# A change to a kernel

A Trainium2 kernel in Tile for eight cores. Each change is traced through the code before it is run; then its result is given, and at the end why.

## The inputs

From the reference program:

~~~python
kernel_name = 'mk_adj_resnorm_d1_adj_r2_d9d0b1'
_drawn_inputs = setup_float32
def setup_float32(seed: int=0):
    np.random.seed(seed)
    _w = jnp.asarray
    def _rec_inputs():
        import jax
        import jax.numpy as jnp
        _gk = jax.random.key(0)
        x = -0.0005207 + 1.001 * jax.random.normal(jax.random.fold_in(_gk, 1), (8192, 128), jnp.float32)
        _a = jax.random.bernoulli(jax.random.fold_in(_gk, 2), 0.000488281, (8192, 8192))
        _a = jnp.logical_or(_a, jnp.swapaxes(_a, -1, -2))
        _a = jnp.logical_or(_a, jnp.eye(8192, dtype=bool))
        _af = _a.astype(jnp.float32)
        adj = _af
        return (x, adj)
    x, adj = _rec_inputs()
    def _L0_gnn_setup():
        import jax, jax.numpy as jnp
        import numpy as np
        NEG_INF = -9000000000000000.0
        NEG_SLOPE = 0.2
        key = jax.random.key(0)
        k1, k2, k3, k4 = jax.random.split(key, 4)
        N, d_in, d_out = (4096, 128, 128)
        x = jax.random.normal(k1, (N, d_in), dtype=jnp.float32)
        adj = jax.random.randint(k2, (N, N), 0, 2).astype(jnp.float32)
        W = jax.random.normal(k3, (d_in, d_out), dtype=jnp.float32) * (1.0 / np.sqrt(d_in))
        a = jax.random.normal(k4, (2 * d_out,), dtype=jnp.float32) * (1.0 / np.sqrt(2 * d_out))
        return {'x': x, 'adj': adj, 'W': W, 'a': a}
    _L0_gnn_all = _L0_gnn_setup()
    _L0_gnn_in = {k: v for k, v in _L0_gnn_all.items() if k in ('W', 'a')}
    del _L0_gnn_all
    return {'x': x, 'adj': adj, 'L0_gnn_W': _L0_gnn_in['W'], 'L0_gnn_a': _L0_gnn_in['a']}
def setup_float32(seed=0):
    import zlib
    import numpy as np
    out = dict(_drawn_inputs(seed))
    spreads = {}
    factors = {}
    for name, (base, spread) in spreads.items():
        noise = np.random.default_rng([zlib.crc32(name.encode()), seed]).standard_normal(out[name].shape)
        drawn = base * np.exp(spread * noise) if base else spread * noise
        out[name] = jnp.asarray(drawn.astype(out[name].dtype))
    for name, factor in factors.items():
        out[name] = (out[name] * factor).astype(out[name].dtype)
    return out
def setup_inputs():
    return {k: jnp.asarray(v).astype(jnp.bfloat16) for k, v in setup_float32(0).items()}
~~~

## The kernel

This version passes the check below.

~~~python
from concourse import bass, mybir
from concourse.libnrt import PhysicalAddress, get_dma_mask_from_physical, logical_to_physical_core_id
BF = mybir.dt.bfloat16
F32 = mybir.dt.float32
Alu = mybir.AluOpType
Act = mybir.ActivationFunctionType
AX = mybir.AxisListType
ENG = mybir.EngineType
D = 128
R = 1024
RT = R // 128
U = 32
NP = 4
PC = 2
NO = RT // PC
LIM = 40.0
LOGK = -40.0
RCLAMP = 2.718281828 ** (0.8 * LIM + 0.5 + LOGK)
def input_shard_spec():
    return {"adj": (("core_a", "core_b", "hbm"), None), "x": (("core_a", "core_b", "hbm"), None)}
def kernel(tc, ins, outs):
    nc = tc.nc
    x, adj, W, a = ins["x"], ins["adj"], ins["L0_gnn_W"], ins["L0_gnn_a"]
    out = outs[0]
    SYNC = mybir.DependencyInfo(mybir.DependencyClass.Sync, mybir.DependencyReason.DATA)
    POOL_UNITS = {u for u in range(U - 4) if u % 10 in (1, 3, 5, 7)}
    NBUF = 20
    with (
        tc.sbuf_pool(name="const", bufs=1) as cp,
        tc.sbuf_pool(name="adjp", bufs=NBUF) as ap_,
        tc.sbuf_pool(name="work", bufs=3) as wp,
        tc.psum_pool(name="psum", bufs=1) as pp,
        tc.manual_schedule(),
    ):
        def const(name, shape, dtype=F32):
            return cp.tile(shape, dtype, name=name)
        x_own = const("x_own", [128, RT, D], BF)
        w_sb = const("w_sb", [128, D], BF)
        a_sb = const("a_sb", [128, 2, D], BF)
        ident = const("ident", [128, 128], BF)
        ident_f = const("ident_f", [128, 128])
        zero = const("zero", [128, 512], BF)
        mhalf = const("mhalf", [128, PC])
        logk = const("logk", [128, 1])
        prod = const("prod", [128, 2, D])
        wa = const("wa", [128, 2])
        wa4 = const("wa4", [128, 4], BF)
        wlo = const("wlo", [128, 2])
        wsb = const("wsb", [128, 2, 128], BF)
        wmean = const("wmean", [128, 1])
        wc = const("wc", [128, D], BF)
        xT = const("xT", [128, 2, 2, 64, 4], BF)
        xTn = xT[:].rearrange("d a h q t -> d (a h q t)").rearrange("d (n m) -> d n m", n=RT)
        xTo = xT[:].rearrange("d a h q t -> d a t (h q)")
        xw_own = const("xw_own", [128, RT, D], BF)
        xw = const("xw", [128, NP, 8, 2, D], BF)
        t_own = const("t_own", [128, RT])
        c_own = const("c_own", [128, RT])
        tcol = const("tcol", [128, 8, RT])
        s_own = const("s_own", [128, RT])
        ts0 = const("ts0", [128, RT, 4])
        rb = const("rb", [128, 2, 2, 256], BF)
        b_col = const("b_col", [128, 8, RT])
        adjd = const("adjd", [128, RT], BF)
        ro = const("ro", [128, RT])
        bo = const("bo", [128, RT])
        nod = const("nod", [128, RT])
        dfix = const("dfix", [128, RT])
        dg = const("dg", [128, RT, 128], BF)
        rec = const("rec", [128, D + 1])
        every = const("every", [128, 8, RT, D], BF)
        y_all = const("y_all", [128, RT, D], BF)
        xc = const("xc", [128, RT, D])
        xs = const("xs", [128, RT])
        xm = const("xm", [128, RT])
        zs = const("zs", [128, RT, 2, 64])
        v = const("v", [128, RT, D])
        vj = const("vj", [128, PC, D], BF)
        ss = const("ss", [128, RT])
        rstd = const("rstd", [128, RT])
        rs = const("rs", [128, RT])
        nc.sync.dma_start(out=x_own[:].rearrange("p (a t) d -> p a t d", a=2), in_=x[:, :].rearrange("(a p t) d -> p a t d", a=2, t=4))
        nc.scalar.dma_start(out=w_sb[:], in_=W[:, :])
        nc.sync.dma_start(out=a_sb[:], in_=a[:].rearrange("(o k d) -> o k d", o=1, k=2).to_broadcast([128, 2, D]))
        adj_v = adj[:, :].rearrange("(a p t) (r k j) -> p a t k r j", a=2, t=4, r=8, k=NP)
        adj_t = []
        def load_adj(after=None):
            u = len(adj_t)
            at = ap_.tile([128, 4, 2, 256], BF, name="at")
            k, r = u % 16 // 4, u % 4 * 2
            ld = nc.sync.dma_start(out=at[:], in_=adj_v[:, u // 16, :, k, r:r + 2, :])
            if after is not None:
                tc.add_manual_dep(ld.ins, after.ins.name, SYNC, reason="behind the exchange")
            adj_t.append(at)
        for _ in range(3):
            load_adj()
        pid = nc.sync.partition_id()
        nc.gpsimd.memset(ident[:], 1.0)
        nc.gpsimd.affine_select(out=ident[:], in_=ident[:], pattern=[[-1, 128]], compare_op=Alu.is_equal,
                                fill=0.0, base=0, channel_multiplier=1)
        nc.vector.memset(zero[:], 0.0)
        nc.vector.memset(logk[:], LOGK)
        nc.vector.memset(mhalf[:], -0.5)
        nc.vector.tensor_copy(ident_f[:], ident[:])
        zT = pp.tile([128, 2, 512], F32, name="zT")
        sc = zT[:, 0, 0:RT * 4].rearrange("p (n k) -> p n k", k=4)
        for _ in range(6):
            nc.tensor.matmul(zT[:, 1, :], zero[:, 0:128], zero[:], start=True, stop=True)
        nc.vector.tensor_tensor(prod[:], a_sb[:], w_sb[:].rearrange("p (o d) -> p o d", o=1).to_broadcast([128, 2, D]),
                                Alu.mult)
        nc.vector.tensor_reduce(out=wa[:], in_=prod[:], axis=AX.X, op=Alu.add)
        nc.vector.tensor_copy(wa4[:, 0:2], wa[:])
        nc.vector.tensor_tensor(wlo[:], wa[:], wa4[:, 0:2], Alu.subtract)
        nc.vector.tensor_copy(wa4[:, 2:4], wlo[:])
        pt = pp.tile([128, 2, 8, 128], BF, name="pta", bufs=3)
        for h in range(2):
            for k in range(4):
                nc.tensor.transpose(pt[:, h, k, :], x_own[:, h * 4 + k, :], ident[:])
        nc.vector.tensor_copy(xTo[:, 0], pt[:, 0, 0:4])
        nc.scalar.copy(xTo[:, 1], pt[:, 1, 0:4])
        for n in range(RT):
            nc.tensor.matmul(sc[:, n, :], xTn[:, n], wa4[:], start=True, stop=True)
        for k in range(2):
            nc.vector.tensor_scalar(wsb[:, k, :], zero[:, 0:128], wa4[:, 2 * k:2 * k + 1], None, Alu.add)
        nc.vector.tensor_reduce(out=wmean[:], in_=w_sb[:], axis=AX.X, op=Alu.add)
        nc.vector.tensor_copy(ts0[:], sc)
        t_inst = nc.vector.tensor_tensor(t_own[:], ts0[:, :, 1], ts0[:, :, 3], Alu.add)
        nc.vector.tensor_scalar(wmean[:], wmean[:], -1.0 / D, None, Alu.mult)
        nc.vector.tensor_scalar(wc[:], w_sb[:], wmean[:], None, Alu.add)
        nc.scalar.activation(c_own[:], t_own[:], Act.Exp, scale=0.2)
        sbc = pp.tile([128, 2, 512], F32, name="pta", bufs=3)
        for al in range(2):
            for h in range(2):
                for k in range(2):
                    nc.tensor.matmul(sbc[:, al, h * 256:(h + 1) * 256], wsb[:, k, :],
                                     xT[:, al, h].rearrange("d q t -> d t q"),
                                     start=k == 0, stop=k == 1)
        pw = pp.tile([128, 2, 4, D], F32, name="pta", bufs=3)
        for n in range(RT):
            nc.tensor.matmul(pw[:, n // 4, n % 4, :], xTn[:, n], wc[:], start=True, stop=True)
        nc.vector.tensor_copy(xw_own[:, :, D - 1], c_own[:])
        def evac_xw(n):
            src, dst, c = pw[:, n // 4, n % 4, 0:D - 1], xw_own[:, n, 0:D - 1], c_own[:, n:n + 1]
            if n % 2:
                return nc.vector.tensor_scalar(dst, src, c, None, Alu.mult)
            return nc.scalar.activation(dst, src, Act.Copy, scale=c)
        evac_xw(0)
        e_inst = evac_xw(1)
        ccm = tc.collective(replica_groups=[list(range(8))], shared_outs=[tcol[:], xw[:], every[:]], sems=1 + NP + NO)
        cc = ccm.__enter__()
        inc = cc.remote_dma_broadcast_einops(tcol[:], t_own[:], remote_sem=cc.sems[0], repeat="R p f -> S p R f")
        def send_xw(k):
            inc = cc.remote_dma_broadcast_einops(
                xw[:, k].rearrange("p r e d -> p r (e d)"), xw_own[:, 2 * k:2 * k + 2, :].rearrange("p n d -> p (n d)"),
                remote_sem=cc.sems[1 + k], repeat="R p f -> S p R f")
            cc.wait_inc(cc.sems[1 + k], inc, acquire=[xw[:, k]])
        send_xw(0)
        cc.wait_inc(cc.sems[0], inc, acquire=[tcol[:]])
        for al in range(2):
            rba = rb[:, al].rearrange("p h f -> p (h f)")
            nc.scalar.activation(rba, sbc[:, al, :], Act.Exp, bias=logk[:], scale=-0.8)
            nc.vector.tensor_scalar(rba, rba, RCLAMP, None, Alu.min)
            if al == 0:
                nc.scalar.activation(b_col[:], tcol[:], Act.Exp, bias=logk[:], scale=0.8)
        for n in range(2, RT):
            evac_xw(n)
        nc.gpsimd.tensor_copy(rec[:, 0:D - 1], ident_f[:, 0:D - 1])
        nc.gpsimd.tensor_scalar(rec[:, D - 1:D], ident_f[:, D - 1:D], 1.0, None, Alu.subtract)
        nc.gpsimd.tensor_copy(rec[:, D:D + 1], ident_f[:, D - 1:D])
        jobs = [
            lambda: nc.vector.tensor_tensor(s_own[:], ts0[:, :, 0], ts0[:, :, 2], Alu.add),
            lambda: nc.scalar.activation(ro[:], s_own[:], Act.Exp, bias=logk[:], scale=-0.8),
            lambda: nc.scalar.activation(bo[:], t_own[:], Act.Exp, bias=logk[:], scale=0.8),
            lambda: nc.vector.tensor_scalar(ro[:], ro[:], RCLAMP, None, Alu.min),
            lambda: nc.vector.tensor_scalar(nod[:], adjd[:], 0.0, None, Alu.is_le),
            lambda: nc.vector.tensor_tensor(bo[:], bo[:], ro[:], Alu.max),
            lambda: nc.vector.tensor_tensor(dfix[:], bo[:], nod[:], Alu.mult),
        ]
        for n in range(RT):
            jobs.append(lambda n=n: nc.scalar.activation(dg[:, n, :], ident[:], Act.Copy, scale=dfix[:, n:n + 1]))
        for t in range(RT):
            jobs.append(lambda t=t: nc.scalar.activation(xc[:, t, :], x_own[:, t, :], Act.Copy, accum_out=xs[:, t:t + 1]))
        jobs.append(lambda: nc.scalar.mul(xm[:], xs[:], -1.0 / D))
        for t in range(RT):
            jobs.append(lambda t=t: nc.scalar.activation(xc[:, t, :], x_own[:, t, :], Act.Identity, bias=xm[:, t:t + 1]))
        pts, pTs, gts = {}, {}, {}
        def tile_of(u, e):
            return u % 16 // 4, u % 4 * 2 + e // 2, e % 2
        def stage_tr(u):
            at = adj_t[u]
            pt = pp.tile([128, 2, 4, 4, 64], BF, name="pta", bufs=3)
            for e in range(4):
                for t in range(4):
                    for h in range(2):
                        q = slice(h * 64, (h + 1) * 64)
                        nc.tensor.transpose(pt[:, h, e, t, :], at[q, t, e // 2, e % 2 * 128:e % 2 * 128 + 128], ident[q, q])
            pts[u] = pt
        def stage_g(u):
            gt = wp.tile([128, 2, 4, 256], BF, name="gt", bufs=4)
            for e in range(4):
                k, r, e2 = tile_of(u, e)
                n = 2 * k + e2
                nc.vector.tensor_scalar(gt[:, :, e, :], rb[:, u // 16], b_col[:, r, n:n + 1], None, Alu.max)
            gts[u] = gt
        def stage_ew(u):
            pT = wp.tile([128, 2, 4, 256], BF, name="pT", bufs=8)
            f = lambda ap: ap.rearrange("p h e r -> p (h e r)")
            pin = pts[u][:].rearrange("p h e t q -> p (h e t q)")
            if u in POOL_UNITS:
                av = wp.tile([128, 2048], BF, name="av", bufs=2)
                nc.scalar.activation(av[:], pin, Act.Sign)
                last = nc.gpsimd.tensor_tensor(f(pT[:]), av[:], f(gts[u][:]), Alu.mult)
            else:
                last = nc.vector.tensor_tensor(f(pT[:]), pin, f(gts[u][:]), Alu.min)
            pTs[u] = pT
            return last
        done = [0, 0]
        def stage_mm(u):
            al = u // 16
            for e in range(4):
                k, r, e2 = tile_of(u, e)
                nc.tensor.matmul(zT[:, al, :], xw[:, k, r, e2, :], pTs[u][:, :, e, :],
                                 start=(not done[al] and e == 0), stop=(done[al] == 15 and e == 3))
            done[al] += 1
            if done[al] == (12 if al == 0 else 4):
                for n in range(4 * al, 4 * al + 4):
                    h, q0 = n % 4 // 2, n % 2 * 32
                    z = zT[:, al, h * 256:(h + 1) * 256].rearrange("d (t q) -> d t q", q=64)
                    nc.tensor.matmul(
                        z[:, :, q0:q0 + 32], xw_own[:, n, :], dg[:, n, :].rearrange("k (q t) -> k t q", t=4),
                        start=False, stop=False, skip_group_check=True)
        out_v = out[:, :].rearrange("(r a p t) d -> p a r t d", r=8, a=2, t=4)
        def evac_z(al):
            t4 = slice(al * 4, al * 4 + 4)
            zv = zT[:, al, :].rearrange("p (h t q) -> p h t q", h=2, q=64)
            nc.scalar.copy(zs[:, t4, 0, :], zv[:, 0])
            nc.vector.tensor_copy(zs[:, t4, 1, :], zv[:, 1])
        def residual(c):
            ph = pp.tile([128, PC, 512], F32, name="pta", bufs=3)
            for k in range(PC):
                t = c * PC + k
                nc.tensor.matmul(ph[:, k, 0:D + 1], zs[:, t, :, :].rearrange("p h q -> p (h q)"), rec[:], start=True, stop=True)
            nc.vector.reciprocal(rs[:, c * PC:(c + 1) * PC], ph[:, :, D])
            for k in range(PC):
                t = c * PC + k
                nc.vector.scalar_tensor_tensor(v[:, t, :], ph[:, k, 0:D], rs[:, t:t + 1], xc[:, t, :], Alu.mult, Alu.add)
                nc.scalar.activation(vj[:, k, :], v[:, t, :], Act.Square, accum_out=ss[:, t:t + 1])
        def finish(c):
            ts_ = slice(c * PC, (c + 1) * PC)
            nc.gpsimd.tensor_scalar(rstd[:, ts_], ss[:, ts_], 1.0 / D, 1e-5, Alu.mult, Alu.add)
            nc.gpsimd.tensor_tensor(rstd[:, ts_], rstd[:, ts_], mhalf[:], Alu.pow)
            for k in range(PC):
                t = c * PC + k
                nc.vector.tensor_scalar(y_all[:, t, :], v[:, t, :], rstd[:, t:t + 1], None, Alu.mult)
        def to_rank0(cs):
            for arm in tc.SwitchCoreId([ENG.Pool, ENG.SP]):
                rank = arm.logical % 8
                first = arm.logical - rank
                node = arm.node_id_4
                dst = logical_to_physical_core_id(first, node)
                for c in cs:
                    ts_ = slice(c * PC, (c + 1) * PC)
                    al, t0 = c * PC // 4, c * PC % 4
                    sem = cc.sems[1 + NP + c]
                    if rank:
                        pa = PhysicalAddress.from_phys(dst, node_id=node)
                        cc.remote_dma(every[:, rank, ts_, :], y_all[:, ts_, :], remote_sem=sem, pid=pa.pnc, routing_id=pa.rid,
                                      dma_engine_mask=get_dma_mask_from_physical(int(arm) % 128, dst))
                    else:
                        inc = sum(bin(get_dma_mask_from_physical(logical_to_physical_core_id(first + r, node), dst)).count("1")
                                  for r in range(1, 8))
                        cc.wait_inc(sem, inc, acquire=[every[:, 1:8, ts_, :]])
                        nc.sync.dma_start(out=out_v[:, al, 0, t0:t0 + PC, :], in_=y_all[:, ts_, :])
                        nc.sync.dma_start(out=out_v[:, al, 1:8, t0:t0 + PC, :], in_=every[:, 1:8, ts_, :])
        load_adj(after=e_inst)
        nc.sync.dma_start(
            out=adjd[:], in_=adj[:, :].flatten()[bass.ds(pid * R, R, 8 * R + 1)].rearrange("(n p) -> p n", n=RT))
        for _ in range(2):
            load_adj()
        pieces = {1: 1, 3: 2, 5: 3}
        half = [lambda: evac_z(0), lambda: residual(0), lambda: residual(1), lambda: finish(0), lambda: finish(1)]
        sched = {}
        for u in range(U):
            sched.setdefault(u // 2 + (3 if u in POOL_UNITS else 1), []).append(u)
        for b in range(U // 2 + 3):
            us = [u for u in (2 * b, 2 * b + 1) if u < U]
            for u in us:
                stage_tr(u)
            for u in sorted(us, key=lambda u: u not in POOL_UNITS):
                stage_g(u)
            for u in sorted(us, key=lambda u: u not in POOL_UNITS):
                last = stage_ew(u)
                if u in pieces:
                    send_xw(pieces[u])
                    if u != 1:
                        load_adj(after=last)
                elif u == 0:
                    load_adj(after=last)
            while len(adj_t) < min(U, [10, 14, U][min(b, 2)], 2 * b + 2 + NBUF):
                load_adj()
            if b >= 2:
                for _ in range(min(3, len(jobs))):
                    jobs.pop(0)()
            for u in sched.get(b, []):
                stage_mm(u)
            if done[0] == 16 and half:
                half.pop(0)()
                if not half:
                    to_rank0([0, 1])
        evac_z(1)
        residual(2)
        residual(3)
        finish(2)
        to_rank0([2])
        finish(3)
        to_rank0([3])
        ccm.__exit__(None, None, None)
~~~

## The check

Each version is built for the chip and then run in the instruction-level simulator with its race detector on. The run must end, and the outputs must be finite and agree with the reference within bounds. A version can fail by a data race, a semaphore race, a deadlock, NaN or inf, wrong values, a read of memory that it has not written, or a refusal by the build. The simulator fills memory that was never written with NaN and refuses most reads of bytes that still belong to an earlier tile. Tile gives a tile its slot at its first write; tiles of one tag take their slots in the order in which the code first writes them, while other ready work may be reordered; a deadlock over slots is found when the kernel is built.

## Change 1, to the kernel above

~~~diff
--- before.py
+++ after.py
@@ -23,8 +23,9 @@
     x, adj, W, a = ins["x"], ins["adj"], ins["L0_gnn_W"], ins["L0_gnn_a"]
     out = outs[0]
     SYNC = mybir.DependencyInfo(mybir.DependencyClass.Sync, mybir.DependencyReason.DATA)
-    POOL_UNITS = {u for u in range(U - 4) if u % 10 in (1, 3, 5, 7)}
-    NBUF = 20
+    POOL_UNITS = {0, 2, 5, 7, 9, 12, 16, 18, 20, 23, 25, 27}
+    ACT_G = {9, 12, 18, 20, 23, 25}
+    NBUF = 18
     with (
         tc.sbuf_pool(name="const", bufs=1) as cp,
         tc.sbuf_pool(name="adjp", bufs=NBUF) as ap_,
@@ -61,6 +62,7 @@
         ts0 = const("ts0", [128, RT, 4])
         rb = const("rb", [128, 2, 2, 256], BF)
         b_col = const("b_col", [128, 8, RT])
+        nb_col = const("nb_col", [128, 8, RT])
         adjd = const("adjd", [128, RT], BF)
         ro = const("ro", [128, RT])
         bo = const("bo", [128, RT])
@@ -164,6 +166,7 @@
                 nc.scalar.activation(b_col[:], tcol[:], Act.Exp, bias=logk[:], scale=0.8)
         for n in range(2, RT):
             evac_xw(n)
+        nc.scalar.mul(nb_col[:], b_col[:], -1.0)
         nc.gpsimd.tensor_copy(rec[:, 0:D - 1], ident_f[:, 0:D - 1])
         nc.gpsimd.tensor_scalar(rec[:, D - 1:D], ident_f[:, D - 1:D], 1.0, None, Alu.subtract)
         nc.gpsimd.tensor_copy(rec[:, D:D + 1], ident_f[:, D - 1:D])
@@ -196,12 +199,24 @@
                         nc.tensor.transpose(pt[:, h, e, t, :], at[q, t, e // 2, e % 2 * 128:e % 2 * 128 + 128], ident[q, q])
             pts[u] = pt
         def stage_g(u):
+            if u in ACT_G:
+                return
             gt = wp.tile([128, 2, 4, 256], BF, name="gt", bufs=4)
             for e in range(4):
                 k, r, e2 = tile_of(u, e)
                 n = 2 * k + e2
                 nc.vector.tensor_scalar(gt[:, :, e, :], rb[:, u // 16], b_col[:, r, n:n + 1], None, Alu.max)
             gts[u] = gt
+        def act_g(u):
+            gt = gts[u] = wp.tile([128, 2, 4, 256], BF, name="gta", bufs=2)
+            for e in range(4):
+                k, r, e2 = tile_of(u, e)
+                n = 2 * k + e2
+                yield lambda e=e, r=r, n=n: dif.append(wp.tile([128, 2, 256], F32, name="dif", bufs=2)) or nc.scalar.activation(
+                    dif[-1][:], rb[:, u // 16], Act.Relu, bias=nb_col[:, r, n:n + 1])
+                yield lambda e=e, r=r, n=n: nc.scalar.activation(
+                    gt[:, :, e, :], dif[-1][:], Act.Identity, bias=b_col[:, r, n:n + 1])
+        dif = []
         def stage_ew(u):
             pT = wp.tile([128, 2, 4, 256], BF, name="pT", bufs=8)
             f = lambda ap: ap.rearrange("p h e r -> p (h e r)")
@@ -245,10 +260,11 @@
                 t = c * PC + k
                 nc.vector.scalar_tensor_tensor(v[:, t, :], ph[:, k, 0:D], rs[:, t:t + 1], xc[:, t, :], Alu.mult, Alu.add)
                 nc.scalar.activation(vj[:, k, :], v[:, t, :], Act.Square, accum_out=ss[:, t:t + 1])
-        def finish(c):
+        def scale(c):
             ts_ = slice(c * PC, (c + 1) * PC)
             nc.gpsimd.tensor_scalar(rstd[:, ts_], ss[:, ts_], 1.0 / D, 1e-5, Alu.mult, Alu.add)
             nc.gpsimd.tensor_tensor(rstd[:, ts_], rstd[:, ts_], mhalf[:], Alu.pow)
+        def finish(c):
             for k in range(PC):
                 t = c * PC + k
                 nc.vector.tensor_scalar(y_all[:, t, :], v[:, t, :], rstd[:, t:t + 1], None, Alu.mult)
@@ -277,39 +293,52 @@
             out=adjd[:], in_=adj[:, :].flatten()[bass.ds(pid * R, R, 8 * R + 1)].rearrange("(n p) -> p n", n=RT))
         for _ in range(2):
             load_adj()
-        pieces = {1: 1, 3: 2, 5: 3}
-        half = [lambda: evac_z(0), lambda: residual(0), lambda: residual(1), lambda: finish(0), lambda: finish(1)]
+        pieces = {0: 1, 2: 2, 5: 3}
+        half = [lambda: evac_z(0), lambda: residual(0), lambda: (residual(1), scale(0)), lambda: scale(1),
+                lambda: finish(0), lambda: (finish(1), to_rank0([0, 1]))]
         sched = {}
+        gjobs = []
         for u in range(U):
             sched.setdefault(u // 2 + (3 if u in POOL_UNITS else 1), []).append(u)
         for b in range(U // 2 + 3):
             us = [u for u in (2 * b, 2 * b + 1) if u < U]
             for u in us:
                 stage_tr(u)
+                while gjobs and gjobs[0][0] <= u:
+                    for job in gjobs.pop(0)[1]:
+                        job()
             for u in sorted(us, key=lambda u: u not in POOL_UNITS):
                 stage_g(u)
             for u in sorted(us, key=lambda u: u not in POOL_UNITS):
                 last = stage_ew(u)
                 if u in pieces:
                     send_xw(pieces[u])
-                    if u != 1:
+                    if u:
                         load_adj(after=last)
-                elif u == 0:
+                elif u == 1:
                     load_adj(after=last)
             while len(adj_t) < min(U, [10, 14, U][min(b, 2)], 2 * b + 2 + NBUF):
                 load_adj()
+            for u in (2 * b + 6, 2 * b + 7):
+                if u in ACT_G:
+                    gjobs.append((u, list(act_g(u))))
             if b >= 2:
-                for _ in range(min(3, len(jobs))):
-                    jobs.pop(0)()
+                for _ in range(3):
+                    if jobs:
+                        jobs.pop(0)()
+                    if gjobs:
+                        gjobs[0][1].pop(0)()
+                        if not gjobs[0][1]:
+                            gjobs.pop(0)
             for u in sched.get(b, []):
                 stage_mm(u)
             if done[0] == 16 and half:
                 half.pop(0)()
-                if not half:
-                    to_rank0([0, 1])
         evac_z(1)
         residual(2)
         residual(3)
+        scale(2)
+        scale(3)
         finish(2)
         to_rank0([2])
         finish(3)
~~~

### Trace

1. Hunks in order.
 - `POOL_UNITS` becomes an explicit set, `ACT_G` is new, and `NBUF` goes from 20 to 18 (tag `at`).
 - `nb_col`, F32 [128,8,8], is new and is written by `nc.scalar.mul(nb_col[:], b_col[:], -1.0)`.
 - `stage_g` skips `ACT_G` units. The generator `act_g` fills tag `gta` (2 slots) through tag `dif` (2 slots) on ScalarE.
 - `finish` is split into `scale` and `finish`.
 - `pieces` and the load conditions change, `half` has six entries, and the `gjobs` queue is added.
 - The tail calls `scale(2)` and `scale(3)`.

2. Space.
 - One `at` slot is 4·2·256·2 = 4096 bytes, so two fewer free 8192. `gta` adds 8192, `dif` adds 2·2048 = 4096 and `nb_col` adds 256. Net growth is 4352 bytes.
 - Large constants: `x_own` through `wc` are 6400 without the small ones. `xT` and `xw_own` add 4096, `xw` 16384, `tcol` and `ts0` 384, `rb` 2048, `b_col` and `nb_col` 512, `dg` 2048, `rec` 516. `every` adds 16384, `y_all` 2048, `xc`, `zs` and `v` 12288, `vj` 512. The sum is 63620.
 - Nineteen small tiles padded even to 128 bytes add 2432, and `rec` padding adds 124, giving 66176.
 - Pools: `at` 73728; `gt` 16384, `pT` 32768, `av` 8192, `gta` 8192 and `dif` 4096, together 69632.
 - The total is 209536. The Trainium skill's page on SBUF gives about 208 KiB usable, 212992. About 3.4 KiB remain, barring builder reservations that are not printed.

3. Does `act_g` bind the right names? `list(act_g(u))` runs the body once, so `gt = gts[u] = wp.tile(...)` is made at listing. `e`, `r` and `n` are bound as defaults, and `gt` and `u` are locals of that generator call. `dif.append(...) or nc.scalar.activation(...)` evaluates the activation, because `append` returns None. `dif[-1]` in the second job of a pair is the tile of the first, provided pairs never interleave. Only `gjobs[0]` is popped, so they do not. `dif = []` is set before any job runs.

4. Is every `ACT_G` tile complete before `stage_ew` reads it? Each unit has 8 jobs.
 - Unit 9 is queued at b=1 (2+7). Three jobs run at b=2, three at b=3. At b=4, after `stage_tr(9)`, `gjobs[0][0] <= u` drains the last two before `stage_ew(9)`.
 - Unit 12 is queued at b=3: three at b=4, three at b=5, two drained at b=6.
 - Unit 18 is queued at b=6: 3, 3, then 2 at b=8, where the emptied entry is popped and the third trip takes one job of 20.
 - Unit 20 has three more at b=9, and four are drained at b=10.
 - Unit 23 has three at b=10, five drained at b=11. Unit 25 has three at b=11, five drained at b=12.
 - The inner `if gjobs` is tested on every trip, so no empty pop occurs. Four groups of two jobs cover all e, so no `gta` bytes stay unwritten.

5. Can `gta` deadlock with two slots? First writes go 9, 12, 18, 20, 23, 25.
 - 18 starts at b=6, and 9 was read at b=4.
 - 20 starts at b=8, after 12 was read at b=6.
 - 23 starts at b=10 after 18's read at b=9.
 - 25 starts at b=11 after 20's read at b=10.
 - Each releasing Pool multiply needs a `Sign` earlier on the ScalarE queue, so ScalarE waits only for work that its own earlier instructions feed. `dif` is written and read by one queue, and Tile tracks the dependency.

6. Operands. `activation` takes `rb` BF in SBUF with a [128,1] F32 bias, and writes F32 then BF in SBUF; the Trainium skill's ScalarE page allows a per-partition bias. `nb_col` follows `b_col`'s Exp on the same engine, with the dependency tracked, and precedes every job.

7. Are the values right? Relu(rb − b) + b is max(rb, b). Where b is larger the result is exactly b. Otherwise the fp32 subtract and add err by fp32 rounding before the bf16 store. Magnitudes near e^-40 are normal in fp32. All six `ACT_G` units belong to `POOL_UNITS`, where `Sign` of a 0/1 matrix multiplies the result, consistent with `min` in the other branch.

8. Adjacency loads. Three, one and two give 6. At b=0, u=1 loads one, then the loop reaches 10. At b=1, u=2 loads one, then 14. At b=2, u=5 loads one, then the loop reaches min(32, 24) = 24. Tile 23 takes the slot of tile 5, whose `stage_tr(5)` is already issued at b=2. At b=6 the bound is 32. `ew(5)` needs only tile 5, loaded before the gated one, so `after=last` closes no cycle.

9. Exchange pieces. Piece 1 is sent in b=0 and first used by units 4 to 7 from b=3 (unit 4). Piece 2 goes at b=1, used by unit 8 at b=5. Piece 3 goes at b=2, used by unit 13 at b=7. `xw_own` is complete before the loop, and each k still has its own semaphore and a single send, so no count changes.

10. `pT` and `av`. Eight `pT` slots are enough for the tiles of four trips. A Pool unit of trip b−4 is multiplied at b−1, so its read precedes the reuse. The third `av` (unit 5) waits for unit 0's multiply, issued earlier on Pool. The remaining `gt` tiles are read in the trip that writes them.

11. Accumulation. Bank 0 begins with unit 1 at b=1 with `start`. Cumulative counts are 1, 2, 4, 6, 8, 11, 13 for b=1 to 7, so the twelfth comes at b=7. `dg` 0 to 3 are jobs 7 to 10, done by b=5, and all eight by b=6. Unit 12 is sixteenth at b=9 and carries `stop`. Bank 1 starts with unit 17 at b=9, its fourth unit comes after b=6, and it ends at b=16 with unit 31.

12. `half` pops at b=9 to 14: `evac_z(0)`, `residual(0)`, `residual(1)` with `scale(0)`, `scale(1)`, `finish(0)`, `finish(1)` with `to_rank0([0, 1])`. The loop runs to b=18, so all six run. Each `scale(c)` follows `residual(c)` and precedes `finish(c)`, so `ss` and `rstd` are written first; the tail does likewise. The last Pool unit, 27, is at b=13, before the blocking wait.

13. PSUM. `ph` still takes `pta` slots. At b=11 `stage_tr(22)` waits for an evacuation issued at b=10, behind unit 20's drained jobs, which wait only on unit 12's long-issued read. No cycle appears.

14. Nothing found reaches a failure. The riskiest new access is the Pool read of a `gta` tile filled in pieces, closed by `while gjobs and gjobs[0][0] <= u`. The residual doubt is space, with about 3.4 KiB spare. The forecast is that the version passes.

Verdict before the run: it passes the check (chance of passing: 88 in 100).

### Result

The version passed the check.

## Why change 1 passed

A near version read memory that it had not written, or went out of bounds:

~~~text
concourse.bass_interp.WorkerFailure: Worker process crashed during simulation: 4 (exit code 1), 6 (exit code 1), 7 (exit code 1)
Worker 4 raised RuntimeError: Attempt to read data for sbuf tensor nb_col_133 (id: 31) accessed memory that's uninitialized
(The other workers' errors are in this exception's `raised`, and on stderr.)
~~~

From that version to this one:

~~~diff
--- before.py
+++ after.py
@@ -167,9 +167,9 @@
         for n in range(2, RT):
             evac_xw(n)
+        nc.scalar.mul(nb_col[:], b_col[:], -1.0)
         nc.gpsimd.tensor_copy(rec[:, 0:D - 1], ident_f[:, 0:D - 1])
         nc.gpsimd.tensor_scalar(rec[:, D - 1:D], ident_f[:, D - 1:D], 1.0, None, Alu.subtract)
         nc.gpsimd.tensor_copy(rec[:, D:D + 1], ident_f[:, D - 1:D])
         jobs = [
-            lambda: nc.scalar.mul(nb_col[:], b_col[:], -1.0),
             lambda: nc.vector.tensor_tensor(s_own[:], ts0[:, :, 0], ts0[:, :, 2], Alu.add),
             lambda: nc.scalar.activation(ro[:], s_own[:], Act.Exp, bias=logk[:], scale=-0.8),
@@ -325,12 +325,10 @@
             if b >= 2:
                 for _ in range(3):
+                    if jobs:
+                        jobs.pop(0)()
                     if gjobs:
                         gjobs[0][1].pop(0)()
                         if not gjobs[0][1]:
                             gjobs.pop(0)
-                    elif jobs:
-                        jobs.pop(0)()
-                if len(jobs) > 17 or (jobs and not gjobs):
-                    jobs.pop(0)()
             for u in sched.get(b, []):
                 stage_mm(u)
~~~

The new read most easily broken is `nb_col[:, r, n:n + 1]`, the bias of the first activation of each pair in `act_g`. Its only writer is `nc.scalar.mul(nb_col[:], b_col[:], -1.0)`. In the passing version that line stands directly after the `evac_xw` loop, so it is traced before the main loop and before any `act_g` job. Rule, from the code: where a core writes a tile itself, the writer must be traced ahead of the tile's first reader.

The near version broke this. There the `mul` was the head of `jobs`, while the loop served `gjobs` first and reached `jobs` only through `elif jobs`. Unit 9 is listed at b=1 with eight jobs, so at b=2 all three trips ran its jobs, and the first of them already reads `nb_col`. The `mul` came only afterwards, from `if len(jobs) > 17 or (jobs and not gjobs)`. The message, "sbuf tensor nb_col_133 ... accessed memory that's uninitialized", names that tile; that unit 9's first job is the reader follows from the code.

The second hunk also pops an ordinary job before each `gjobs` job. With the `mul` outside the list, this pacing no longer decides the write of `nb_col`. Left at the head of `jobs` under the new order, the `mul` would still come first (not run).

On a chip. No chip run of this version is shown, and a pass in the simulator leaves that open.

The trace in hindsight. The forecast was right. Step 6 decided it: `nb_col` follows `b_col`'s Exp and "precedes every job". Step 14 ranked the `gta` fill as riskiest, whereas the near version failed at `nb_col`.

Step 12 is false in "before the blocking wait": `cc.wait_inc`, as called here, executes nothing and holds no engine; later accesses to the acquired `every` slices wait, here rank 0's SP store from `every`.

The other numbers recount, 209536 bytes included. The pass settles the space doubt. Step 12 left `xc` unchecked: jobs 24 and 25 (from 0) are issued by b=10, ahead of `residual(0)` in that trip.

To carry over. When a change adds a derived constant read by jobs from a new queue, find its writer and run the first loop trips to see which is issued first; a writer placed in a deferred job list is safe only if that list is served ahead of the readers.
